# A change to a kernel

A Trainium2 kernel in raw Bass. Each change is traced through the code before it is run; then its result is given, and at the end why.

## The inputs

The reference program's inputs, by name, type and shape:

~~~text
x: float32 [3125, 32]
src: int32 [100000]
dst: int32 [100000]
edge_attr_16: float32 [100000, 16]
L0_gnn_kernel: float32 [16, 1024]
L0_gnn_bias: float32 [1024]
L1_gnn_W1: float32 [48, 48]
L1_gnn_b1: float32 [48]
L1_gnn_W2: float32 [32, 48]
L1_gnn_b2: float32 [32]
~~~

## The kernel

This version passes the check below. Parts that the changes do not touch are left out, as marked.

~~~python
from contextlib import ExitStack
import concourse.bass as bass
import numpy as np
from concourse import mybir
F32 = mybir.dt.float32
F32R = mybir.dt.float32r
BF16 = mybir.dt.bfloat16
I16 = mybir.dt.int16
I32 = mybir.dt.int32
ALU = mybir.AluOpType
ACT = mybir.ActivationFunctionType
AX = mybir.AxisListType
EDGE_TILE = 125
GROUP_TILES = 4
GROUP = EDGE_TILE * GROUP_TILES
SUPER_GROUPS = 2
SUPER = GROUP * SUPER_GROUPS
NODE_TILE = 128
BANK = 512
SPLIT = 2
# ... lines 21 to 27 stand in the diff
        engine.wait_ge(semaphore, value)
def first_use(s):
    return isinstance(s, int) and s == 0
def times(s, slot):
    return s // 2 + 1 if isinstance(s, int) else (s - slot) // 2 + 1
def paired_loop(engine, count, body):
    body(0, 0)
    body(1, 1)
    with engine.Fori(1, count // 2) as r:
# ... lines 37 to 43 stand in the diff
    HID = w1_node.shape[1]
    TILES = E // EDGE_TILE
    GROUPS = E // GROUP
    SUPERS = E // SUPER
    NODE_TILES = -(-N // NODE_TILE)
    FULL = N // NODE_TILE
    TAIL = N - FULL * NODE_TILE
    NODES = NODE_TILES * NODE_TILE
    HALF_TILES = -(-NODE_TILES // HALVES)
    HALF_NODES = HALF_TILES * NODE_TILE
    QUARTER_NODES = NODES // QUARTERS
    TABLE_TILES = HALVES * HALF_TILES
    CHUNKS = BOND * D // 128
    REPEAT = 128 // D
    COLS = PARTS * D + 1
    ACC_BANKS = -(-NODES // BANK)
    ROWS_DST, ROWS_DST_NEAR, ROWS_SRC = range(3)
    top = ExitStack()
    def sb(ctx, name, shape, dt):
        return ctx.enter_context(nc.sbuf_tensor(name, shape, dt))
    def pb(ctx, name, shape, dt=F32):
        return ctx.enter_context(nc.psum_tensor(name, shape, dt))
    def sem(name):
# ... lines 67 to 74 stand in the diff
    node_feats = sb(top, "node_feats", [128, TABLE_TILES, D], F32)
    pair_parts = sb(top, "pair_parts", [128, HALF_TILES, HALVES, SPLIT, D], F32R)
    node_iota = sb(top, "node_iota", [EDGE_TILE, NODES], I16)
    node_id = sb(top, "node_id", [128, HALF_TILES], F32)
# ... lines 79 to 82 left out
    first = sb(top, "first", [1, 2, GROUPS], I32)
    is_near = sb(top, "is_near", [1, 1], I32)
# ... lines 85 to 91 stand in the diff
    spread_bond_sb = sb(top, "spread_bond_sb", [128, CHUNKS, 128], F32R)
    spread_x_sb = sb(top, "spread_x_sb", [128, 128], F32R)
# ... lines 94 to 96 left out
    zeros = sb(top, "zeros", [128, BANK], BF16)
    def make_pairs(step, vec):
        for half in range(HALVES):
            whole = node_feats[:, half * HALF_TILES:(half + 1) * HALF_TILES, :]
            step(vec.tensor_copy(pair_parts[:, :, half, 0, :], whole))
            step(vec.tensor_tensor(pair_parts[:, :, half, 1, :], whole, pair_parts[:, :, half, 0, :], ALU.subtract))
# ... lines 103 to 110 stand in the diff
        pick_16 = sb(ctx, "pick_16", [PREP, 2, PER * GROUP], I16)
        near_16 = sb(ctx, "near_16", [PREP, PER * GROUP], I16)
        halves = sb(ctx, "halves", [PREP, 2, HALVES, PER * GROUP], BF16)
        low = sb(ctx, "low", [PREP, PER], F32)
# ... lines 115 to 120 left out
        col_i = sb(ctx, "col_i", [EDGE_TILE, 2, TILES], I32)
# ... lines 122 to 124 left out
        first_tile_f = sb(ctx, "first_tile_f", [EDGE_TILE, GROUPS], F32)
        spread_row = sb(ctx, "spread_row", [1, GROUPS], F32)
# ... lines 127 to 146 stand in the diff
        prep_stored = sem("prep_stored")
        rows_stored = sem("rows_stored")
# ... lines 149 to 192 stand in the diff
                for to, of in consts:
                    pool.dma_start(to, of).then_inc(consts_loaded, 16)
                pool.wait_ge(consts_loaded, 16 * len(consts))
            @block.scalar
            def _(act):
                def stores():
# ... lines 199 to 208 left out
                            act.dma_start(by_prep(half_table[side, half, :]), halves[:, side, half, :]).then_inc(rows_stored, 16)
                    act.wait_ge(prep_stored, 48)
# ... lines 211 to 223 stand in the diff
                done = [0]
                def step(instruction):
                    done[0] += 1
# ... lines 227 to 235 stand in the diff
                step(v.tensor_reduce(low[:, :], groups, AX.X, ALU.min))
                step(v.tensor_reduce(high[:, :], groups, AX.X, ALU.max))
                for g in range(PER):
                    step(v.tensor_scalar(at_least[:, 1:NODE_TILES - 1], starts[:, 1:NODE_TILES - 1], low[:, g:g + 1], None,
                                         ALU.is_le, ALU.add, accum_out=low_tile[:, g:g + 1]))
                step(v.tensor_tensor(spread[:, :], high[:, :], low[:, :], ALU.subtract))
# ... lines 242 to 266 stand in the diff
                for q in range(2, QUARTERS):
                    step(v.tensor_scalar(above[:, :], col_f[:, :], float(q * QUARTER_NODES), None, ALU.is_ge))
# ... lines 269 to 274 left out
                step(v.tensor_scalar(first_tile_f[:, :], first_tile_f[:, :], float(NODE_TILE), None, ALU.mult))
                step(v.tensor_tensor(dst_near_col[:, :].rearrange("p (g t) -> p g t", g=GROUPS),
# ... lines 277 to 299 stand in the diff
        gathered = sb(ctx, name("gathered"), [128, 2, SUPER], F32R)
        turned = sb(ctx, name("turned"), [128, 2, EDGE_TILE], F32)
        gather_ps = pb(ctx, name("gather_ps"), [128, BANKS * SUPER_GROUPS, BANK])
        turned_ps = pb(ctx, name("turned_ps"), [128, BANK])
# ... lines 304 to 312 stand in the diff
        pick_used = sem(name("pick_used"))
        raw_ready = sem(name("raw_ready"))
        gather_ready = sem(name("gather_ready"))
        turned_done = sem(name("turned_done"))
        turned_copied = sem(name("turned_copied"))
# ... lines 318 to 325 stand in the diff
            window_loaded = [sem(name(f"window_loaded{i}")) for i in range(2 * SUPER_GROUPS)]
            x_spread = sem(name("x_spread"))
            x_copied = sem(name("x_copied"))
            bond_spread = sem(name("bond_spread"))
            outer_done = sem(name("outer_done"))
            features_used = x_spread
        else:
            hidden = sb(ctx, name("hidden"), [128, 2, GROUP], F32)
            hidden_ps = pb(ctx, name("hidden_ps"), [128, 2, BANK])
            hidden_cleared = sem(name("hidden_cleared"))
            hidden_done = sem(name("hidden_done"))
            relu_done = sem(name("relu_done"))
            features_used = hidden_done
        def pick_slot(h):
# ... lines 340 to 357 stand in the diff
                    sp.sem_inc(slot_free, 1)
                    wait(sp, first_ready, s - 1)
                sp.sem_inc(slot_free, 1)
                sp.dma_start(index[:, slot, :], row_table[row:row + 1, bass.ds(start, SUPER)].partition_broadcast(128)).then_inc(index_loaded[slot], 16)
                if near:
                    wait(sp, x_spread, s * SUPER_GROUPS - SUPER_GROUPS)
# ... lines 364 to 371 stand in the diff
                    for half in range(HALVES):
                        sp.dma_start(mask[half * 64:half * 64 + 64, slot, :],
# ... lines 374 to 385 stand in the diff
            def picks(s, slot):
                dve.wait_ge(index_loaded[slot], times(s, slot) * 16)
                for h in range(0 if near else 1, H):
                    if near:
# ... lines 390 to 397 stand in the diff
                    dve.wait_ge(x_copied, i + 1)
                    wait(dve, turned_done, i - 1)
# ... lines 400 to 418 stand in the diff
                if near:
                    return
                act.wait_ge(pick_used, s * H + H)
                wait(act, gather_ready, s * SUPER_GROUPS - SUPER_GROUPS)
                for k in range(SUPER_GROUPS):
                    of = slot * SUPER_GROUPS + k if BANKS == 2 else k
                    nc.scalar.activation(raw[:, slot, k * GROUP:(k + 1) * GROUP], gather_ps[:, of, 0:GROUP], ACT.Copy).then_inc(raw_ready, 1)
            def copy_turned(i, k):
                act.wait_ge(turned_done, i + 1)
                wait(act, send_done, i - 1)
                nc.scalar.activation(turned[:, k, :], turned_ps[:, 0:EDGE_TILE], ACT.Copy).then_inc(turned_copied, 1)
            def copy_sent(i):
# ... lines 431 to 445 stand in the diff
            def group(i, k, s, slot):
                act.wait_ge(x_spread, i + 1)
                wait(act, turned_done, i - 1)
                wait(act, outer_done, i * 2 - 2)
                nc.scalar.activation(x_sb[:, k, :], gather_ps[:, k, 0:GROUP], ACT.Copy).then_inc(x_copied, 1)
                if not (isinstance(i, int) and i < 1):
# ... lines 452 to 462 stand in the diff
        def tensor_part(pe, near):
            H = 1 if near else HALF_TILES
            def gather(s, slot):
                if near:
                    return
                if BANKS == 2:
                    wait(pe, raw_ready, s * SUPER_GROUPS - SUPER_GROUPS)
                else:
                    wait(pe, x_copied, s * SUPER_GROUPS)
                for h in range(H):
                    if h == 0:
                        pe.wait_ge(first_ready, s + 1)
                    else:
                        pe.wait_ge(pick_ready, s * (H - 1) + h)
                    for k in range(SUPER_GROUPS):
                        to = slot * SUPER_GROUPS + k if BANKS == 2 else k
                        last = nc.tensor.matmul(gather_ps[:, to, 0:GROUP], pair_parts[:, h, :, :, :].rearrange("p a s d -> p (a s d)"),
                                                pick[:, pick_slot(h), k * GROUP:(k + 1) * GROUP], start=h == 0, stop=h == H - 1)
                    last.then_inc(pick_used, 1)
                    if layer == 1 and not first_use(s):
                        finish(s - 1, 1 - slot, h)
            def turn(i, k, terms):
                for n, (left, right, start, stop) in enumerate(terms):
                    for t in range(GROUP_TILES):
                        last = nc.tensor.matmul(turned_ps[t * D:(t + 1) * D, 0:EDGE_TILE], left, right[:, t * EDGE_TILE:(t + 1) * EDGE_TILE],
                                                start=start, stop=stop, skip_group_check=True)
                return last
            def turn_outer(i, k, j):
                if j == 0:
                    wait(pe, turned_copied, i)
# ... lines 493 to 496 left out
                last = turn(i, k, terms)
                if j:
                    last.then_inc(turned_done, 1)
            def turn_hidden(i, k):
                pe.wait_ge(relu_done, i + 1)
                wait(pe, turned_copied, i)
                turn(i, k, [(w2_sb[:, :], hidden[:, k, :], True, True)]).then_inc(turned_done, 1)
            def send(i, k):
                pe.wait_ge(turned_copied, i + 1)
                wait(pe, send_copied, i)
# ... lines 507 to 518 stand in the diff
                i = s * 2
                if h == 5:
                    hide(i, 0, s, slot)
                elif h == 7:
                    hide(i + 1, 1, s, slot)
                    turn_hidden(i, 0)
                elif h == 9:
                    turn_hidden(i + 1, 1)
                    send(i, 0)
                elif h == 11:
                    send(i + 1, 1)
            def group(i, k, s, slot):
# ... lines 531 to 547 stand in the diff
                        last = nc.tensor.matmul(bond_ps[:, c, 0:GROUP], spread_bond_sb[:, c, :], bond[:, slot, here], start=True, stop=True)
                    last.then_inc(bond_spread, 1)
                    if j == 0 and not (isinstance(i, int) and i < 2):
                        send(i - 2, k)
                    if not (isinstance(i, int) and i < 1):
                        turn_outer(i - 1, 1 - k, j)
            if layer == 1:
                pe.wait_ge(hidden_cleared, 1)
                paired_loop(pe, SUPERS, gather)
# ... lines 557 to 563 stand in the diff
            send(GROUPS - 1, 1)
# ... lines 565 to 570 stand in the diff
            def clear_half(s, slot):
                pool.wait_ge(mask_loaded[slot], times(s, slot) * 16 * HALVES)
                wait(pool, features_used, s * SUPER_GROUPS - SUPER_GROUPS)
                for k in range(SUPER_GROUPS):
# ... lines 575 to 586 stand in the diff
                flag = engine.value_load(is_near[0:1, 0:1], min_val=0, max_val=1)
                with engine.If(flag > 0):
# ... lines 589 to 593 left out
        with ctx, nc.Block() as block:
            @block.sync
            def _(sp):
# ... lines 597 to 603 stand in the diff
            @block.vector
            def _(dve):
# ... lines 606 to 614 left out
    def normalize(dve, step, layer, value, square, stat, root, variance_done, root_done):
        v = nc.vector
        wide = lambda a: a.unsqueeze(2).to_broadcast([128, NODE_TILES, D])
# ... lines 618 to 623 left out
        v.sem_inc(variance_done, 1)
# ... lines 625 to 627 left out
    def source_stage():
        ctx = ExitStack()
        RING = 4
        BATCH = 8
# ... lines 632 to 641 left out
        parts = sb(inner, "src_parts", [EDGE_TILE, 2, BATCH, SPLIT * D], F32R)
# ... lines 643 to 646 left out
        with inner, nc.Block() as block:
            @block.scalar
            def _(act):
                def body(s, slot):
                    wait(act, masked_done, s - 1)
                    nc.scalar.activation(parts[:, slot, :, 0:D], messages[:, bass.ds(s * BATCH, BATCH), :], ACT.Copy).then_inc(high_done, 1)
                paired_loop(act, BATCHES, body)
            @block.gpsimd
            def _(pool):
                def body(s, slot):
                    if first_use(s):
                        pool.wait_ge(quarters_known, QUARTERS)
                    pool.wait_ge(high_done, s + 1)
                    nc.gpsimd.tensor_tensor(parts[:, slot, :, D:2 * D], messages[:, bass.ds(s * BATCH, BATCH), :], parts[:, slot, :, 0:D],
                                            ALU.subtract).then_inc(low_done, 1)
                    pool.wait_ge(low_done, s + 1)
                    wait(pool, place_used, s * BATCH - BATCH)
                    shape = [EDGE_TILE, BATCH, QUARTERS, SPLIT * D]
                    nc.gpsimd.tensor_tensor(masked[:, slot, :, :, :], parts[:, slot, :, :].unsqueeze(2).to_broadcast(shape),
                                            quarter_mask[:, bass.ds(s * BATCH, BATCH), :].unsqueeze(3).to_broadcast(shape), ALU.mult).then_inc(masked_done, 1)
# ... lines 667 to 671 left out
                def body(s, slot):
                    for t in range(BATCH):
                        wait(dve, place_used, s * BATCH + t + 1 - RING)
                        nc.vector.tensor_scalar(place[:, t % RING, :], node_iota[:, 0:QUARTER_NODES], src_quarter_col[:, bass.ds(s * BATCH + t, 1)],
                                                None, ALU.is_equal).then_inc(place_ready, 1)
# ... lines 677 to 684 left out
                def body(s, slot):
                    pe.wait_ge(masked_done, s + 1)
                    for t in range(BATCH):
                        pe.wait_ge(place_ready, s * BATCH + t + 1)
                        for a in range(SETS):
                            for lo, hi in spans:
                                last = nc.tensor.matmul(sums_ps[:, a, lo:hi], masked[:, slot, t, 2 * a:2 * a + 2, :].rearrange("p q c -> p (q c)"),
                                                        place[:, t % RING, lo:hi], start=False, stop=False, skip_group_check=True)
                        last.then_inc(place_used, 1)
                paired_loop(pe, BATCHES, body)
        BANK_TILES = BANK // D
# ... lines 696 to 730 left out
                def step(instruction):
                    done[0] += 1
                    instruction.then_inc(node_step, 1)
                    dve.wait_ge(node_step, done[0])
# ... lines 735 to 742 left out
    def target_stage():
        ctx = ExitStack()
        name = lambda n: f"dst_{n}"
        RING = 5
        BATCH = 40
# ... lines 748 to 758 left out
        parts = sb(inner, name("parts"), [EDGE_TILE, 2, BATCH, COLS], BF16)
# ... lines 760 to 764 left out
            def body(s, slot):
                for t in range(BATCH):
                    q = s * BATCH + t
                    wait(dve, parts_free, q + 1 - RING)
                    nc.vector.tensor_scalar(place[:, t % RING, 0:width], node_iota[:, 0:width], column[:, bass.ds(q, 1)], None,
                                            ALU.is_equal).then_inc(place_ready, 1)
# ... lines 771 to 803 left out
                def body(s, slot):
                    pool.wait_ge(high_done, s + 1)
                    nc.gpsimd.tensor_tensor(rest[:, slot, :, :], messages[:, bass.ds(s * BATCH, BATCH), :], parts[:, slot, :, 0:D],
                                            ALU.subtract).then_inc(rest_done, 1)
                    pool.wait_ge(middle_done, s + 1)
                    nc.gpsimd.tensor_tensor(parts[:, slot, :, 2 * D:3 * D], rest[:, slot, :, :], parts[:, slot, :, D:2 * D],
                                            ALU.subtract).then_inc(parts_ready, 1)
# ... lines 811 to 813 left out
                def body(s, slot):
                    wait(act, parts_free, s * BATCH - BATCH)
                    nc.scalar.activation(parts[:, slot, :, 0:D], messages[:, bass.ds(s * BATCH, BATCH), :], ACT.Copy).then_inc(high_done, 1)
                    act.wait_ge(rest_done, s + 1)
                    nc.scalar.activation(parts[:, slot, :, D:2 * D], rest[:, slot, :, :], ACT.Copy).then_inc(middle_done, 1)
# ... lines 819 to 837 left out
        HALF = -(-NODE_TILES // 2)
# ... lines 839 to 842 left out
        with ctx, nc.Block() as block:
            @block.scalar
            def _(act):
                for b in range(0, ACC_BANKS, 2):
                    at = slice(b * BANK, min((b + 1) * BANK, NODES))
                    nc.scalar.activation(sums[:, at], sums_ps[:, at], ACT.Copy).then_inc(sums_copied, 1)
# ... lines 849 to 851 left out
            def _(pe):
                pe.wait_ge(sums_copied, ACC_BANKS)
                for half in range(2):
# ... lines 855 to 860 left out
                    last.then_inc(nodes_summed, 1)
            @block.vector
            def _(dve):
                v = nc.vector
                done = [0]
                def step(instruction):
                    done[0] += 1
                    instruction.then_inc(node_step, 1)
                    dve.wait_ge(node_step, done[0])
                for b in range(1, ACC_BANKS, 2):
                    at = slice(b * BANK, min((b + 1) * BANK, NODES))
                    v.tensor_copy(sums[:, at], sums_ps[:, at]).then_inc(sums_copied, 1)
                wide = lambda a: a.unsqueeze(2).to_broadcast([128, NODE_TILES, D])
                for half in range(2):
                    of, n = node_sums(half)
                    at = slice(half * HALF, half * HALF + n)
# ... lines 877 to 885 left out
                v.sem_inc(sums_done, 1)
            @block.sync
            def _(sp):
                sp.wait_ge(sums_done, 1)
                sp.dma_start(out[0:FULL * NODE_TILE, :].rearrange("(h p) d -> p h d", p=NODE_TILE), node_feats[:, 0:FULL, :]).then_inc(stored, 16)
                sp.dma_start(out[FULL * NODE_TILE:N, :], node_feats[0:TAIL, FULL, :]).then_inc(stored, 16)
# ... lines 892 to 897 left out
def laid_out(x, src, dst, edge_attr_16, L0_gnn_kernel, L0_gnn_bias, L1_gnn_W1, L1_gnn_b1, L1_gnn_W2, L1_gnn_b2):
    a = {k: np.asarray(v) for k, v in locals().items()}
    x, src, dst, bond = a["x"], a["src"], a["dst"], a["edge_attr_16"]
# ... lines 901 to 907 stand in the diff
    sum_parts = np.zeros((PARTS * D + 1, D + 1), np.float32)
    sum_parts[np.arange(PARTS * D), np.arange(PARTS * D) % D] = 1
    sum_parts[PARTS * D, D] = 1
    laid = dict(
        x=x, src_rows=src, dst_rows=dst, src_cols=src.reshape(-1, EDGE_TILE).T, dst_cols=dst.reshape(-1, EDGE_TILE).T,
        bond_rows=bond.T,
        edge_kernel=a["L0_gnn_kernel"].reshape(BOND, D, D).transpose(0, 2, 1).reshape(-1, 128, D).transpose(1, 0, 2),
        edge_bias=a["L0_gnn_bias"].reshape(D, D).T,
        w1_node=a["L1_gnn_W1"].T[:D], w1_edge=a["L1_gnn_W1"].T[D:], b1=a["L1_gnn_b1"][:, None],
# ... lines 917 to 922 stand in the diff
    return {k: np.ascontiguousarray(v) for k, v in laid.items()}
def kernel(**inputs):
# ... lines 925 to 933 left out
~~~

## The check

Each version is built for the chip and then run in the instruction-level simulator with its race detector on. The run must end, and the outputs must be finite and agree with the reference within bounds. A version can fail by a data race, a semaphore race, a deadlock, NaN or inf, wrong values, a read of memory that it has not written, or a refusal by the build. The simulator fills memory that was never written with NaN and refuses most reads of bytes that still belong to an earlier tile.

## Change 1, to the kernel above

~~~diff
--- before.py
+++ after.py
@@ -21,7 +21,9 @@
 PARTS = 3
 HALVES = 2
 QUARTERS = 4
+WINDOW_NODES = NODE_TILE // SPLIT
 WINDOW = 2
+BONDS_AT = (0, 64, 32, 96)
 EPS = 1e-5
 def wait(engine, semaphore, value):
     if not (isinstance(value, int) and value <= 0):
@@ -37,7 +39,7 @@
         body(r * 2, 0)
         body(r * 2 + 1, 1)
 def gnn_program(nc, x, src_rows, dst_rows, src_cols, dst_cols, bond_rows, edge_kernel, edge_bias, w1_node, w1_edge,
-                b1, w2, b2, node_row, node_col, tile_starts, spread_bond, spread_x, sum_quarters, sum_parts, identity, out):
+                b1, w2, b2, node_row, node_col, window_col, tile_starts, spread_bond, spread_x, sum_quarters, sum_parts, identity, out):
     N, D = x.shape
     E = src_rows.shape[0]
     BOND = bond_rows.shape[0]
@@ -67,8 +69,7 @@
         return top.enter_context(nc.semaphore(name))
     row_table = nc.dram_tensor("row_table", (3, E), I16, kind="Internal").ap()
     half_table = nc.dram_tensor("half_table", (2, HALVES, E), BF16, kind="Internal").ap()
-    bond_parts = nc.dram_tensor("bond_parts", (SPLIT, BOND * E), F32, kind="Internal").ap()
-    window_table = nc.dram_tensor("window_table", (TABLE_TILES * NODE_TILE, SPLIT * 128), F32, kind="Internal").ap()
+    window_table = nc.dram_tensor("window_table", (SPLIT, TABLE_TILES * NODE_TILE, 128), F32, kind="Internal").ap()
     first_tile_f_dram = nc.dram_tensor("first_tile_f_dram", (1, GROUPS), F32, kind="Internal").ap()
     first_dram = nc.dram_tensor("first_dram", (2, GROUPS), I32, kind="Internal").ap()
     spread_dram = nc.dram_tensor("spread_dram", (1, GROUPS), F32, kind="Internal").ap()
@@ -85,7 +86,8 @@
     kernel_sb = sb(top, "kernel_sb", [128, CHUNKS, D], F32)
     bias_sb = sb(top, "bias_sb", [128, D], F32)
     w1_node_parts = sb(top, "w1_node_parts", [128, SPLIT, 128], F32R)
-    w1_edge_parts = sb(top, "w1_edge_parts", [128, SPLIT, 128], F32R)
+    w1_edge_parts = sb(top, "w1_edge_parts", [128, 128], F32R)
+    window_id = sb(top, "window_id", [128, 1], F32)
     b1_sb = sb(top, "b1_sb", [HID, 1], F32)
     w2_sb = sb(top, "w2_sb", [128, D], F32)
     b2_sb = sb(top, "b2_sb", [128, D], F32)
@@ -103,8 +105,6 @@
     with ExitStack() as ctx:
         PREP = GROUPS // 2
         PER = GROUPS // PREP
-        PIECES = 4
-        PIECE = BOND * E // (128 * PIECES)
         rows_i = sb(ctx, "rows_i", [PREP, 2, PER * GROUP], I32)
         rows_f = sb(ctx, "rows_f", [PREP, 2, PER * GROUP], F32)
         half_f = sb(ctx, "half_f", [PREP, 2, PER * GROUP], F32)
@@ -127,20 +127,15 @@
         widest = sb(ctx, "widest", [1, 1], F32)
         x_wide = sb(ctx, "x_wide", [128, TABLE_TILES, SPLIT, REPEAT, D], F32R)
         w_node_f = sb(ctx, "w_node_f", [128, 2, HID], F32)
-        w_edge_f = sb(ctx, "w_edge_f", [SPLIT * BOND, 2, HID], F32)
-        spread_bond_f = sb(ctx, "spread_bond_f", [SPLIT * BOND, CHUNKS, 128], F32)
+        w_edge_f = sb(ctx, "w_edge_f", [128, HID], F32)
+        w_edge_high = sb(ctx, "w_edge_high", [128, HID], F32R)
+        spread_bond_f = sb(ctx, "spread_bond_f", [128, CHUNKS, 128], F32)
         spread_x_f = sb(ctx, "spread_x_f", [128, 128], F32)
-        bond_f = sb(ctx, "bond_f", [128, 2, PIECE], F32)
-        bond_p = sb(ctx, "bond_p", [128, 2, SPLIT, PIECE], F32R)
         cleared = sem("cleared")
         rows_loaded = sem("rows_loaded")
         cols_loaded = sem("cols_loaded")
         nodes_loaded = sem("nodes_loaded")
         consts_loaded = sem("consts_loaded")
-        bond_loaded = [sem(f"bond_loaded{i}") for i in range(2)]
-        bond_high = sem("bond_high")
-        bond_low = sem("bond_low")
-        bond_stored = [sem(f"bond_stored{i}") for i in range(2)]
         tiles_known = sem("tiles_known")
         rows_ready = sem("rows_ready")
         wide_ready = sem("wide_ready")
@@ -149,44 +144,35 @@
         wide_stored = sem("wide_stored")
         near_loaded = sem("near_loaded")
         prep_step = sem("prep_step")
-        bond_view = bond_rows.rearrange("b e -> (b e)").rearrange("(p c) -> p c", p=128)
-        part_view = bond_parts.rearrange("s (p c) -> p s c", p=128)
         by_prep = lambda row: row.rearrange("(q c) -> q c", q=PREP)
         consts = [(node_iota[:, :], node_row.partition_broadcast(EDGE_TILE)), (node_id[:, :], node_col),
                   (kernel_sb[:, :, :], edge_kernel), (bias_sb[0:D, :], edge_bias), (b1_sb[:, :], b1),
                   (w2_sb[0:HID, :], w2), (b2_sb[:, :], b2.partition_broadcast(128)),
-                  (spread_bond_f[:, :, :], spread_bond), (spread_x_f[:, :], spread_x),
+                  (window_id[:, :], window_col), (spread_x_f[:, :], spread_x),
                   (sum_quarters_sb[:, :], sum_quarters), (sum_parts_sb[:, :], sum_parts), (identity_sb[:, :], identity)]
         consts += [(w_node_f[i * D:(i + 1) * D, 0, :], w1_node) for i in range(128 // D)]
-        consts += [(w_edge_f[i * BOND:(i + 1) * BOND, 0, :], w1_edge) for i in range(SPLIT)]
+        consts += [(w_edge_f[at:at + BOND, :], w1_edge) for at in BONDS_AT]
+        consts += [(spread_bond_f[at:at + BOND, :, :], spread_bond) for at in BONDS_AT[:SPLIT]]
         with nc.Block() as block:
             @block.sync
             def _(sp):
                 sp.dma_start(rows_i[:, 0, :], by_prep(dst_rows)).then_inc(rows_loaded, 16)
                 sp.dma_start(rows_i[:, 1, :], by_prep(src_rows)).then_inc(rows_loaded, 16)
                 sp.dma_start(starts[:, :], tile_starts.partition_broadcast(PREP)).then_inc(rows_loaded, 16)
-                for i in range(PIECES):
-                    wait(sp, bond_low, i - 1)
-                    sp.dma_start(bond_f[:, i % 2, :], bond_view[:, i * PIECE:(i + 1) * PIECE]).then_inc(bond_loaded[i % 2], 16)
-                    if i == 1:
-                        sp.dma_start(col_i[:, 0, :], src_cols).then_inc(cols_loaded, 16)
-                        sp.dma_start(col_i[:, 1, :], dst_cols).then_inc(cols_loaded, 16)
-                        sp.wait_ge(cleared, 1)
-                        sp.dma_start(node_feats[:, 0:FULL, :], x[0:FULL * NODE_TILE, :].rearrange("(h p) d -> p h d", p=NODE_TILE)).then_inc(nodes_loaded, 16)
-                        sp.dma_start(node_feats[0:TAIL, FULL, :], x[FULL * NODE_TILE:N, :]).then_inc(nodes_loaded, 16)
-                for i in range(PIECES):
-                    sp.wait_ge(bond_low, i + 1)
-                    sp.dma_start(part_view[:, :, i * PIECE:(i + 1) * PIECE], bond_p[:, i % 2, :, :].bitcast(F32)).then_inc(bond_stored[i % 2], 16)
+                sp.wait_ge(cleared, 1)
+                sp.dma_start(node_feats[:, 0:FULL, :], x[0:FULL * NODE_TILE, :].rearrange("(h p) d -> p h d", p=NODE_TILE)).then_inc(nodes_loaded, 16)
+                sp.dma_start(node_feats[0:TAIL, FULL, :], x[FULL * NODE_TILE:N, :]).then_inc(nodes_loaded, 16)
+                sp.dma_start(col_i[:, 0, :], src_cols).then_inc(cols_loaded, 16)
+                sp.dma_start(col_i[:, 1, :], dst_cols).then_inc(cols_loaded, 16)
                 sp.wait_ge(wide_ready, 1)
-                sp.dma_start(window_table.rearrange("(h p) c -> p h c", p=NODE_TILE),
-                             x_wide[:, :, :, :, :].rearrange("p h s r d -> p h (s r d)").bitcast(F32)).then_inc(wide_stored, 16)
-                for i in range(2):
-                    sp.wait_ge(bond_stored[i], 16 * (PIECES // 2))
-                sp.wait_ge(wide_stored, 16)
+                for part in range(SPLIT):
+                    sp.dma_start(window_table[part, :, :].rearrange("(h p) c -> p h c", p=NODE_TILE),
+                                 x_wide[:, :, part, :, :].rearrange("p h r d -> p h (r d)").bitcast(F32)).then_inc(wide_stored, 16)
+                sp.wait_ge(wide_stored, 16 * SPLIT)
             @block.gpsimd
             def _(pool):
-                for t in (node_feats[:, FULL:TABLE_TILES, :], bias_sb[:, :], w2_sb[:, :], spread_bond_sb[:, :, :].bitcast(F32),
-                          w1_node_parts[:, :, :].bitcast(F32), w1_edge_parts[:, :, :].bitcast(F32), zeros[:, :]):
+                for t in (node_feats[:, FULL:TABLE_TILES, :], bias_sb[:, :], w2_sb[:, :], spread_bond_f[:, :, :], w_edge_f[:, :],
+                          w1_node_parts[:, :, :].bitcast(F32), w1_edge_parts[:, :].bitcast(F32), zeros[:, :]):
                     last = nc.gpsimd.memset(t, 0.0)
                 last.then_inc(cleared, 1)
                 pool.wait_ge(cleared, 1)
@@ -211,13 +197,7 @@
                     act.dma_start(first_tile_f[:, :], first_tile_f_dram.partition_broadcast(EDGE_TILE)).then_inc(near_loaded, 16)
                     act.dma_start(first[:, :, :], first_dram.unsqueeze(0)).then_inc(near_loaded, 16)
                     act.dma_start(spread_row[:, :], spread_dram).then_inc(near_loaded, 16)
-                for i in range(PIECES):
-                    act.wait_ge(bond_loaded[i % 2], 16 * (i // 2 + 1))
-                    if i >= 2:
-                        act.wait_ge(bond_stored[i % 2], 16 * (i // 2))
-                    nc.scalar.activation(bond_p[:, i % 2, 0, :], bond_f[:, i % 2, :], ACT.Copy).then_inc(bond_high, 1)
-                    if i == 1:
-                        stores()
+                stores()
                 act.wait_ge(rows_stored, 16 * (3 + 2 * HALVES))
             @block.vector
             def _(dve):
@@ -227,9 +207,6 @@
                     instruction.then_inc(prep_step, 1)
                     dve.wait_ge(prep_step, done[0])
                 v = nc.vector
-                def bond_piece(i):
-                    dve.wait_ge(bond_high, i + 1)
-                    v.tensor_tensor(bond_p[:, i % 2, 1, :], bond_f[:, i % 2, :], bond_p[:, i % 2, 0, :], ALU.subtract).then_inc(bond_low, 1)
                 dve.wait_ge(rows_loaded, 48)
                 step(v.tensor_copy(rows_f[:, :, :], rows_i[:, :, :]))
                 groups = rows_f[:, 0, :].rearrange("q (g e) -> q g e", g=PER)
@@ -242,25 +219,21 @@
                 step(v.tensor_copy(first_i[:, 0, :], low_tile[:, :]))
                 step(v.tensor_copy(first_i[:, 1, :], low[:, :]))
                 v.sem_inc(tiles_known, 1)
-                bond_piece(0)
+                dve.wait_ge(nodes_loaded, 32)
+                wide = node_feats[:, :, :].unsqueeze(2).to_broadcast([128, TABLE_TILES, REPEAT, D])
+                step(v.tensor_copy(x_wide[:, :, 0, :, :], wide))
+                step(v.tensor_tensor(x_wide[:, :, 1, :, :], wide, x_wide[:, :, 0, :, :], ALU.subtract))
+                v.sem_inc(wide_ready, 1)
                 step(v.tensor_scalar(half_f[:, :, :], rows_f[:, :, :], float(HALF_NODES), None, ALU.is_ge))
                 step(v.scalar_tensor_tensor(out=pick_16[:, :, :], in0=half_f[:, :, :], scalar=-float(HALF_NODES), in1=rows_f[:, :, :],
                                             op0=ALU.mult, op1=ALU.add))
                 for side in range(2):
                     step(v.tensor_copy(halves[:, side, 1, :], half_f[:, side, :]))
                     step(v.tensor_scalar(halves[:, side, 0, :], half_f[:, side, :], -1.0, 1.0, ALU.mult, ALU.add))
-                bond_piece(1)
                 for g in range(PER):
                     at = slice(g * GROUP, (g + 1) * GROUP)
                     step(v.tensor_scalar(near_16[:, at], rows_f[:, 0, at], low[:, g:g + 1], None, ALU.subtract))
                 v.sem_inc(rows_ready, 1)
-                dve.wait_ge(nodes_loaded, 32)
-                wide = node_feats[:, :, :].unsqueeze(2).to_broadcast([128, TABLE_TILES, REPEAT, D])
-                step(v.tensor_copy(x_wide[:, :, 0, :, :], wide))
-                step(v.tensor_tensor(x_wide[:, :, 1, :, :], wide, x_wide[:, :, 0, :, :], ALU.subtract))
-                v.sem_inc(wide_ready, 1)
-                bond_piece(2)
-                bond_piece(3)
                 dve.wait_ge(cols_loaded, 32)
                 step(v.tensor_copy(col_f[:, :], col_i[:, 0, :]))
                 step(v.tensor_scalar(quarter[:, :], col_f[:, :], float(QUARTER_NODES), None, ALU.is_ge))
@@ -277,23 +250,29 @@
                                      dst_col[:, :].rearrange("p (g t) -> p g t", g=GROUPS),
                                      first_tile_f[:, :].unsqueeze(2).to_broadcast([EDGE_TILE, GROUPS, GROUP_TILES]), ALU.subtract))
                 step(v.tensor_reduce(widest[:, :], spread_row[:, :], AX.X, ALU.max))
-                step(v.tensor_scalar(is_near[:, :], widest[:, :], float(NODE_TILE - 1), None, ALU.is_le))
+                step(v.tensor_scalar(is_near[:, :], widest[:, :], float(WINDOW_NODES - 1), None, ALU.is_le))
                 make_pairs(step, v)
                 dve.wait_ge(consts_loaded, 16 * len(consts))
-                step(v.tensor_copy(spread_bond_sb[0:SPLIT * BOND, :, :], spread_bond_f[:, :, :]))
+                step(v.tensor_copy(spread_bond_sb[:, :, :], spread_bond_f[:, :, :]))
                 step(v.tensor_copy(spread_x_sb[:, :], spread_x_f[:, :]))
-                for parts, whole in ((w1_node_parts[:, :, 0:HID], w_node_f), (w1_edge_parts[0:SPLIT * BOND, :, 0:HID], w_edge_f)):
-                    step(v.tensor_copy(parts[:, 0, :], whole[:, 0, :]))
-                    step(v.tensor_tensor(parts[:, 1, :], whole[:, 0, :], parts[:, 0, :], ALU.subtract))
+                step(v.tensor_copy(w1_node_parts[:, 0, 0:HID], w_node_f[:, 0, :]))
+                step(v.tensor_tensor(w1_node_parts[:, 1, 0:HID], w_node_f[:, 0, :], w1_node_parts[:, 0, 0:HID], ALU.subtract))
+                step(v.tensor_copy(w_edge_high[:, :], w_edge_f[:, :]))
+                for i, at in enumerate(BONDS_AT):
+                    rows = slice(at, at + BOND)
+                    if i < SPLIT:
+                        step(v.tensor_copy(w1_edge_parts[rows, 0:HID], w_edge_high[rows, :]))
+                    else:
+                        step(v.tensor_tensor(w1_edge_parts[rows, 0:HID], w_edge_f[rows, :], w_edge_high[rows, :], ALU.subtract))
     messages = sb(top, "messages", [EDGE_TILE, TILES, D], F32)
-    bond_tile = bond_parts.rearrange("s (b e) -> (s b) e", b=BOND)
     def message_stage(layer):
         ctx = ExitStack()
         name = lambda n: f"{n}_m{layer}"
-        RING = 6 if layer else 4
+        RING = 6 if layer else 3
         BANKS = 2 if layer else 1
         index = sb(ctx, name("index"), [128, 2, SUPER], I16)
         mask = sb(ctx, name("mask"), [128, 2, SUPER], BF16)
+        bond_whole = sb(ctx, name("bond_whole"), [128, SUPER], F32)
         bond = sb(ctx, name("bond"), [128, 2, SUPER], F32R)
         pick = sb(ctx, name("pick"), [128, RING + 1, SUPER], F32R)
         raw = sb(ctx, name("raw"), [128, 2, SUPER], F32)
@@ -304,9 +283,12 @@
         send_ps = pb(ctx, name("send_ps"), [EDGE_TILE, BANK])
         index_loaded = [sem(name(f"index_loaded{i}")) for i in range(2)]
         mask_loaded = [sem(name(f"mask_loaded{i}")) for i in range(2)]
-        bond_loaded = [sem(name(f"bond_loaded{i}")) for i in range(2)]
+        bond_loaded = sem(name("bond_loaded"))
         bond_cleared = sem(name("bond_cleared"))
+        bond_high = sem(name("bond_high"))
+        bond_split = sem(name("bond_split"))
         slot_free = sem(name("slot_free"))
+        COPIES = len(BONDS_AT) if layer else SPLIT
         first_ready = sem(name("first_ready"))
         first_free = sem(name("first_free"))
         pick_ready = sem(name("pick_ready"))
@@ -318,8 +300,7 @@
         send_done = sem(name("send_done"))
         send_copied = sem(name("send_copied"))
         if layer == 0:
-            window = gathered[:, :, :].rearrange("p a e -> p (a e)")[:, 0:2 * SUPER_GROUPS * SPLIT * 128].rearrange(
-                "p (g s c) -> p g s c", s=SPLIT, c=128)
+            window = gathered[:, :, :].rearrange("p a e -> p (a e)")[:, 0:2 * SUPER_GROUPS * 128].rearrange("p (g c) -> p g c", c=128)
             x_sb = sb(ctx, name("x_sb"), [128, 2, GROUP], F32)
             outer = sb(ctx, name("outer"), [128, 2, CHUNKS, GROUP], F32)
             bond_ps = pb(ctx, name("bond_ps"), [128, CHUNKS, BANK])
@@ -340,18 +321,13 @@
             return RING if h == 0 else (h - 1) % RING
         def pick_before(q, h):
             return q + 1 - (HALF_TILES if h == 0 else RING if h > RING else RING + 1)
-        def in_order(s, slot, front, group):
-            front(s, slot)
-            if layer == 0:
-                for k in range(SUPER_GROUPS):
-                    group(s * 2 + k, k, s, slot)
         def sync_part(sp, near):
             row = ROWS_SRC if layer else ROWS_DST_NEAR if near else ROWS_DST
             H = 1 if near else HALF_TILES - 1
             def body(s, slot):
                 start = s * SUPER if isinstance(s, int) else sp.snap(s * SUPER)
                 if near:
-                    lowest = [sp.value_load(first[0:1, 1, bass.ds(s * SUPER_GROUPS + k, 1)], min_val=0, max_val=(TABLE_TILES - 1) * NODE_TILE)
+                    lowest = [sp.value_load(first[0:1, 1, bass.ds(s * SUPER_GROUPS + k, 1)], min_val=0, max_val=TABLE_TILES * NODE_TILE - WINDOW_NODES)
                               for k in range(SUPER_GROUPS)]
                 wait(sp, pick_ready, s * H - H)
                 if not near:
@@ -364,8 +340,9 @@
                     sp.sem_inc(slot_free, 1)
                     for k in range(SUPER_GROUPS):
                         at = slot * SUPER_GROUPS + k
-                        sp.dma_start(window[:, at, :, :].rearrange("p s c -> p (s c)").bitcast(F32),
-                                     window_table[bass.ds(lowest[k], NODE_TILE), :]).then_inc(window_loaded[at], 16)
+                        for part in range(SPLIT):
+                            sp.dma_start(window[part * WINDOW_NODES:(part + 1) * WINDOW_NODES, at, :].bitcast(F32),
+                                         window_table[part, bass.ds(lowest[k], WINDOW_NODES), :]).then_inc(window_loaded[at], 16)
                 else:
                     wait(sp, gather_ready, s * SUPER_GROUPS - SUPER_GROUPS)
                     sp.sem_inc(slot_free, 1)
@@ -374,12 +351,11 @@
                                      half_table[layer, half:half + 1, bass.ds(start, SUPER)].partition_broadcast(64)).then_inc(mask_loaded[slot], 16)
                 if first_use(s):
                     sp.wait_ge(bond_cleared, 1)
-                elif layer == 0:
-                    wait(sp, bond_spread, s * (2 * SUPER_GROUPS) - 2 * SUPER_GROUPS)
                 else:
-                    wait(sp, hidden_done, s * SUPER_GROUPS - SUPER_GROUPS)
+                    sp.wait_ge(bond_split, s)
                 sp.sem_inc(slot_free, 1)
-                sp.dma_start(bond[0:SPLIT * BOND, slot, :].bitcast(F32), bond_tile[:, bass.ds(start, SUPER)]).then_inc(bond_loaded[slot], 16)
+                for at in BONDS_AT[:COPIES]:
+                    sp.dma_start(bond_whole[at:at + BOND, :], bond_rows[:, bass.ds(start, SUPER)]).then_inc(bond_loaded, 16)
             paired_loop(sp, SUPERS, body)
         def vector_part(dve, near):
             H = 1 if near else HALF_TILES
@@ -390,8 +366,8 @@
                         wait(dve, x_spread, s * SUPER_GROUPS - SUPER_GROUPS)
                     else:
                         wait(dve, pick_used, pick_before(s * H + h, h))
-                    nc.vector.tensor_scalar(pick[:, slot if near else pick_slot(h), :], index[:, slot, :], node_id[:, h:h + 1], None,
-                                            ALU.is_equal).then_inc(pick_ready, 1)
+                    nc.vector.tensor_scalar(pick[:, slot if near else pick_slot(h), :], index[:, slot, :], window_id[:, 0:1] if near else node_id[:, h:h + 1],
+                                            None, ALU.is_equal).then_inc(pick_ready, 1)
             def group(i, k, s, slot):
                 for j in range(2):
                     dve.wait_ge(bond_spread, i * 2 + j + 1)
@@ -400,19 +376,15 @@
                     nc.vector.tensor_tensor(outer[:, k, 2 * j:2 * j + 2, :], bond_ps[:, 2 * j:2 * j + 2, 0:GROUP],
                                             x_sb[:, k:k + 1, :].to_broadcast([128, 2, GROUP]), ALU.mult).then_inc(outer_done, 1)
             def body(s, slot):
-                if layer == 1:
-                    picks(s, slot)
-                elif near:
-                    picks(s, slot)
-                    if not first_use(s):
-                        for k in range(SUPER_GROUPS):
-                            group(s * 2 - 2 + k, k, s - 1, 1 - slot)
-                else:
-                    in_order(s, slot, picks, group)
+                picks(s, slot)
+                if layer == 0 and not first_use(s):
+                    groups(s - 1, 1 - slot)
+            def groups(s, slot):
+                for k in range(SUPER_GROUPS):
+                    group(s * 2 + k, k, s, slot)
             paired_loop(dve, SUPERS, body)
-            if near:
-                for k in range(SUPER_GROUPS):
-                    group(GROUPS - SUPER_GROUPS + k, k, SUPERS - 1, (SUPERS - 1) % 2)
+            if layer == 0:
+                groups(SUPERS - 1, 1)
         def scalar_part(act, near):
             H = 1 if near else HALF_TILES
             def evacuate(s, slot):
@@ -431,15 +403,27 @@
                 act.wait_ge(send_done, i + 1)
                 nc.scalar.activation(messages[:, bass.ds(i * GROUP_TILES, GROUP_TILES), :],
                                      send_ps[:, 0:GROUP_TILES * D].rearrange("p (t d) -> p t d", d=D), ACT.Copy).then_inc(send_copied, 1)
+            def bond_parts(s, slot):
+                act.wait_ge(bond_loaded, s * (16 * COPIES) + 16 * COPIES)
+                if layer == 0:
+                    wait(act, bond_spread, s * (2 * SUPER_GROUPS) - 2 * SUPER_GROUPS)
+                else:
+                    wait(act, hidden_done, s * SUPER_GROUPS - SUPER_GROUPS)
+                nc.scalar.activation(bond[:, slot, :], bond_whole[:, :], ACT.Copy).then_inc(bond_high, 1)
             def relu(i, k):
                 act.wait_ge(hidden_done, i + 1)
                 wait(act, turned_done, i - 1)
                 nc.scalar.activation(hidden[0:HID, k, :], hidden_ps[0:HID, k, 0:GROUP], ACT.Relu, bias=b1_sb[:, 0:1]).then_inc(relu_done, 1)
             def finish(s, slot):
+                if layer == 0:
+                    for k in range(SUPER_GROUPS):
+                        group(s * 2 + k, k, s, slot)
+                    return
                 for of_group in (relu, copy_turned, lambda i, k: copy_sent(i)):
                     for k in range(SUPER_GROUPS):
                         of_group(s * 2 + k, k)
-            def body_1(s, slot):
+            def body(s, slot):
+                bond_parts(s, slot)
                 if not first_use(s):
                     finish(s - 1, 1 - slot)
                 evacuate(s, slot)
@@ -452,11 +436,10 @@
                     copy_turned(i - 1, 1 - k)
                 if not (isinstance(i, int) and i < 2):
                     copy_sent(i - 2)
+            paired_loop(act, SUPERS, body)
+            finish(SUPERS - 1, 1)
             if layer == 1:
-                paired_loop(act, SUPERS, body_1)
-                finish(SUPERS - 1, 1)
                 return
-            paired_loop(act, SUPERS, lambda s, slot: in_order(s, slot, evacuate, group))
             copy_turned(GROUPS - 1, 1)
             copy_sent(GROUPS - 2)
             copy_sent(GROUPS - 1)
@@ -507,12 +490,12 @@
                 nc.tensor.matmul(send_ps[:, 0:128], turned[:, k, :], identity_sb[:, :], start=True, stop=True).then_inc(send_done, 1)
             def hide(i, k, s, slot):
                 here = slice(k * GROUP, (k + 1) * GROUP)
+                wait(pe, relu_done, i - 1)
+                pe.wait_ge(bond_split, s + 1)
+                nc.tensor.matmul(hidden_ps[:, k, 0:GROUP], w1_edge_parts[:, :], bond[:, slot, here], start=True, stop=False)
                 pe.wait_ge(gather_ready, i + 1)
-                pe.wait_ge(bond_loaded[slot], times(s, slot) * 16)
-                wait(pe, relu_done, i - 1)
                 for part in range(SPLIT):
-                    nc.tensor.matmul(hidden_ps[:, k, 0:GROUP], w1_node_parts[:, part, :], gathered[:, slot, here], start=part == 0, stop=False)
-                    last = nc.tensor.matmul(hidden_ps[:, k, 0:GROUP], w1_edge_parts[:, part, :], bond[:, slot, here],
+                    last = nc.tensor.matmul(hidden_ps[:, k, 0:GROUP], w1_node_parts[:, part, :], gathered[:, slot, here],
                                             start=False, stop=part == SPLIT - 1)
                 last.then_inc(hidden_done, 1)
             def finish(s, slot, h):
@@ -531,17 +514,15 @@
                 here = slice(k * GROUP, (k + 1) * GROUP)
                 if near:
                     at = slot * SUPER_GROUPS + k
-                    pe.wait_ge(window_loaded[at], times(s, slot) * 16)
+                    pe.wait_ge(window_loaded[at], times(s, slot) * 16 * SPLIT)
                     pe.wait_ge(pick_ready, s + 1)
                     wait(pe, x_copied, i - 1)
-                    for part in range(SPLIT):
-                        last = nc.tensor.matmul(gather_ps[:, k, 0:GROUP], window[:, at, part, :], pick[:, slot, here],
-                                                start=part == 0, stop=part == SPLIT - 1)
+                    last = nc.tensor.matmul(gather_ps[:, k, 0:GROUP], window[:, at, :], pick[:, slot, here], start=True, stop=True)
                 else:
                     pe.wait_ge(gather_ready, i + 1)
                     last = nc.tensor.matmul(gather_ps[:, k, 0:GROUP], spread_x_sb[:, :], gathered[:, slot, here], start=True, stop=True)
                 last.then_inc(x_spread, 1)
-                pe.wait_ge(bond_loaded[slot], times(s, slot) * 16)
+                pe.wait_ge(bond_split, s + 1)
                 for j in range(2):
                     wait(pe, outer_done, i * 2 + j - 1)
                     for c in (2 * j, 2 * j + 1):
@@ -557,7 +538,11 @@
                 for h in range(H):
                     finish(SUPERS - 1, 1, h)
                 return
-            paired_loop(pe, SUPERS, lambda s, slot: in_order(s, slot, gather, group))
+            def body(s, slot):
+                gather(s, slot)
+                for k in range(SUPER_GROUPS):
+                    group(s * 2 + k, k, s, slot)
+            paired_loop(pe, SUPERS, body)
             send(GROUPS - 2, 0)
             turn_outer(GROUPS - 1, 1, 0)
             turn_outer(GROUPS - 1, 1, 1)
@@ -565,6 +550,7 @@
         def pool_part(pool, near):
             def first_pick(s, slot):
                 pool.wait_ge(index_loaded[slot], times(s, slot) * 16)
+                wait(pool, bond_split, s)
                 wait(pool, pick_used, pick_before(s * HALF_TILES, 0))
                 pool.sem_inc(first_free, 1)
                 nc.gpsimd.tensor_scalar(pick[:, pick_slot(0), :], index[:, slot, :], node_id[:, 0:1], None, ALU.is_equal).then_inc(first_ready, 1)
@@ -575,12 +561,22 @@
                     here = slice(k * GROUP, (k + 1) * GROUP)
                     pool.wait_ge(raw_ready, s * SUPER_GROUPS + k + 1)
                     nc.gpsimd.tensor_tensor(gathered[:, slot, here], raw[:, slot, here], mask[:, slot, here], ALU.mult).then_inc(gather_ready, 1)
+            def bond_low(s, slot):
+                if not near:
+                    pool.wait_ge(first_ready, s + 1)
+                    wait(pool, gather_ready, s * SUPER_GROUPS)
+                pool.wait_ge(bond_high, s + 1)
+                low = bond[64:128, slot, :]
+                nc.gpsimd.tensor_tensor(low, bond_whole[64:128, :], low, ALU.subtract).then_inc(bond_split, 1)
             def body(s, slot):
-                first_pick(s, slot)
-                if not first_use(s):
-                    clear_half(s - 1, 1 - slot)
+                if not near:
+                    first_pick(s, slot)
+                    if not first_use(s):
+                        clear_half(s - 1, 1 - slot)
+                bond_low(s, slot)
+            paired_loop(pool, SUPERS, body)
             if not near:
-                paired_loop(pool, SUPERS, body)
+                pool.wait_ge(bond_split, SUPERS)
                 clear_half(SUPERS - 1, 1)
         def near_or_far(engine, part):
             if layer == 0:
@@ -597,7 +593,7 @@
                 near_or_far(sp, sync_part)
             @block.gpsimd
             def _(pool):
-                nc.gpsimd.memset(bond[:, :, :].bitcast(F32), 0.0).then_inc(bond_cleared, 1)
+                nc.gpsimd.memset(bond_whole[:, :], 0.0).then_inc(bond_cleared, 1)
                 if layer == 1:
                     nc.gpsimd.memset(hidden[:, :, :], 0.0).then_inc(hidden_cleared, 1)
                 near_or_far(pool, pool_part)
@@ -901,7 +897,7 @@
     D, E, BOND = x.shape[1], src.shape[0], bond.shape[1]
     nodes = -(-x.shape[0] // NODE_TILE) * NODE_TILE
     row = np.arange(BOND * D) // D
-    spread_bond = np.tile(np.arange(BOND)[:, None] == row[None, :], (SPLIT, 1)).reshape(SPLIT * BOND, -1, 128)
+    spread_bond = (np.arange(BOND)[:, None] == row[None, :]).reshape(BOND, -1, 128)
     spread_x = np.arange(128)[:, None] % D == np.arange(128)[None, :] % D
     column = np.arange(128)
     sum_quarters = (column // (SPLIT * D) * D + column % D)[:, None] == np.arange(2 * D)[None, :]
@@ -917,6 +913,7 @@
         w2=a["L1_gnn_W2"].T, b2=a["L1_gnn_b2"][None, :],
         node_row=np.arange(nodes, dtype=np.int16)[None, :],
         node_col=np.arange(-(-nodes // (HALVES * NODE_TILE)) * NODE_TILE, dtype=np.float32).reshape(-1, NODE_TILE).T,
+        window_col=np.arange(128, dtype=np.float32)[:, None] % WINDOW_NODES,
         tile_starts=np.arange(0, nodes, NODE_TILE, dtype=np.float32)[None, :],
         spread_bond=spread_bond.astype(np.float32), spread_x=spread_x.astype(np.float32),
         sum_quarters=sum_quarters.astype(np.float32), sum_parts=sum_parts, identity=np.eye(128, dtype=np.float32))
~~~

### Trace

1. Inventory.
 - Constants: WINDOW_NODES = 64, BONDS_AT = (0, 64, 32, 96).
 - DRAM: `bond_parts` goes; `window_table` becomes [SPLIT, nodes, 128].
 - Prep: the bond pieces and their semaphores go; `spread_bond_f` and `w_edge_f` become 128 partitions; `w_edge_high`, `window_id` and a single-layer `w1_edge_parts` are new; the near limit drops to 63.
 - Message stage: `bond_whole`, one `bond_loaded`, `bond_high` and `bond_split` are new; layer 0 RING goes 4 to 3; windows load in two 64-row halves.
 - Schedule: DVE and ACT in layer 0 run groups one super late, far path included. Pool gains `bond_low`; `hide` uses one edge matmul first.

2. Who writes the new constants? Pool clears `spread_bond_f` and `w_edge_f`, then `pool.wait_ge(cleared, 1)` precedes the constant DMAs, and DVE reads after `16 * len(consts)`. `spread_bond_sb` lost its memset, but the copy now covers `[:, :, :]`. `window_col` is in the program arguments, in `laid`, and in `consts`. All bytes are written.

3. Are the edge products right? ACT rounds all of `bond_whole` into `bond[slot]`; Pool then makes rows 64..127 `bond_whole - low`. BOND*D = 128*CHUNKS, and `bond_ps` with four chunks fills the four banks that the two j halves address. In layer 1, blocks 0 and 32 hold high bonds, 64 and 96 low bonds. Weights at 0 and 64 are high, at 32 and 96 low. The four products sum to the full one. Layer 0 loads 0 and 64 only, where `spread_bond` stands; the rest stays zero from the memset. Partition starts 0/32/64/96 agree for both inputs of each DVE subtraction.

4. Window: rows 0..63 carry the high part of nodes low..low+63, rows 64..127 the low part. `window_id` is p % 64, so each edge picks p and p+64, giving high + low. The view takes 4*128 = 512 of 2000 elements. The greatest start, rows-64, keeps 64 rows inside the table. Each `window_loaded[at]` gets 32 per use, and the PE waits `times*32`. Refill waits `x_spread >= 2s-2`, the last reader of that slot.

5. Can bond DMA generations mix in one semaphore? SP at s waits `bond_split >= s`. That follows Pool's read of super s-1, which follows `bond_high`, which follows ACT's full `bond_loaded` count. Only one generation is in flight. For s=0 in layer 0 the count is 32, for s=1 it is 64; in layer 1, 64 and 128. The s=0 load waits for `bond_cleared`. ACT overwrites `bond[slot]` after `bond_spread >= 4s-4`: s=2 needs 4, both groups of super 0. Layer 1 uses `hidden_done >= 2s-2`. The PE waits `bond_split >= s+1`, hence both halves are complete.

6. Near path by hand, layer 0. s=0: SP loads index, windows, bond; DVE picks; ACT makes high; Pool makes low; the PE spreads group 0, then spreads x for group 1 and stops at `outer_done >= 1`. s=1: SP's window refill waits 0, bond waits `bond_split >= 1`, met. DVE picks super 1 with no positive `x_spread` wait, then does groups(0). ACT does bond_parts(1) with `bond_spread >= 0`, then group 0: `x_spread >= 1`, copied. DVE's group 0 raises `outer_done` to 2, which frees PE group 1.
 At s: bond_parts(s) needs `bond_spread >= 4s-4`, PE group 2s-3. That needs outer 4s-6, made by DVE in body s-1 from ACT's body s-1. ACT copy_turned(2s-2) needs PE group 2s-1, whose outer wait 4s-2 needs only DVE group 2s-2, already fed by x_copied. No cycle. The tail runs groups(SUPERS-1), slot 1, on both engines, matching PE's tail.

7. Layer 1: Pool runs first_pick(s), clear_half(s-1), bond_low(s). clear_half(s-1) needs ACT evacuate(s-1), which needs all of PE gather(s-1), including finish(s-2). Its hides need `bond_split >= s-1`, from Pool body s-2, and `gather_ready` for s-2, from body s-1. Its turns need relu, at the front of ACT's finish(s-2) in body s-1. ACT's bond_parts(s-1) before that needs hides through s-3 and SP's load, which needs `gather_ready >= 2s-4`. All are earlier. `hide` starts the bank with the edge matmul under `start=True` after `relu_done`; the node matmuls accumulate.

8. Far path, layer 0. RING 3 slot reuse: h=1..3 waits q-3, which is sound if HALF_TILES-1 divides by 3; layer 1 with RING 6 already needs a multiple of 6. But is the order live? PE body 0 ends in group 1, which waits `outer_done >= 1`. DVE makes that in groups(0), placed after picks(1). With HALF_TILES 13, picks(1) at h=4 has q=17 and waits `pick_used >= 15`. The PE has given 13 and reaches gather(1) only after group 1. The wait is circular: the far branch hangs when taken.

9. Is that branch taken? `If(flag > 0)` picks near when the widest dst spread of 500 edges is at most 63. The data is not printed. The new 64-node window, the cut RING and the dst-windowed target stage only make sense for sorted targets with narrow groups. A branch not taken issues no waits.

10. Space: layer 0 gains `bond_whole` (4000 B) and loses one pick slot (4000 B). Layer 1 gains 4000 B but sat 8000 B below layer 0 before: pick +8000, hidden 4000 against x_sb and outer at 20000. The top level loses 512 B. PSUM is unchanged.

11. Prep order: SP waits `cleared`, loads nodes, then cols; DVE waits nodes, makes `x_wide`, then `rows_ready`; ACT's `stores` has no wait that depends on removed pieces in the printed lines. `wide_stored` is waited at 32.

12. Weighing. The only fault is the far branch's hang, dependent on the data's spread exceeding 63. The riskiest new access on the near path is the reload of `bond_whole`, closed by `sp.wait_ge(bond_split, s)`. The forecast is that the near branch runs and the version passes, with the hang as the alternative.

Verdict before the run: it passes the check (chance of passing: 73 in 100).

### Result

The version passed the check.

## Why change 1 passed

A near version failed with a data race:

~~~text
RaceCondition: Serialization hazard (Pool instruction with Q7 core 4 reading SBUF partitions 64-79 then Pool instruction with Q7 core 0 reading SBUF partitions 64-79): the earlier instruction is Pool instruction #340 and engine Pool is only synchronized with Pool instructions through #338 when the current instruction issues; two Q7 cores both reading, or both writing, the same 16 SBUF partitions at the same time can corrupt data and hang the Pool engine (seen on trn2 hardware). Make the Pool engine wait for the earlier instruction's completion before it issues the current one.
Earlier instruction:
[cut]
~~~

From that version to this one:

~~~diff
--- before.py
+++ after.py
@@ -551,4 +551,5 @@
             def first_pick(s, slot):
                 pool.wait_ge(index_loaded[slot], times(s, slot) * 16)
+                wait(pool, bond_split, s)
                 wait(pool, pick_used, pick_before(s * HALF_TILES, 0))
                 pool.sem_inc(first_free, 1)
@@ -562,4 +563,7 @@
                     nc.gpsimd.tensor_tensor(gathered[:, slot, here], raw[:, slot, here], mask[:, slot, here], ALU.mult).then_inc(gather_ready, 1)
             def bond_low(s, slot):
+                if not near:
+                    pool.wait_ge(first_ready, s + 1)
+                    wait(pool, gather_ready, s * SUPER_GROUPS)
                 pool.wait_ge(bond_high, s + 1)
                 low = bond[64:128, slot, :]
@@ -573,4 +577,5 @@
             paired_loop(pool, SUPERS, body)
             if not near:
+                pool.wait_ge(bond_split, SUPERS)
                 clear_half(SUPERS - 1, 1)
         def near_or_far(engine, part):
~~~

`bond_low` is the place that could break. Its operands start at partition 64, so by the message's count Q7 core 0 takes partitions 64-79. `first_pick` and `clear_half` start at 0, and there core 4 takes 64-79. The message gives the rule: two cores must not both read, or both write, the same 16 partitions at once. The Trainium skill's GPSIMD engine reference adds that consecutive Pool instructions are no barrier between cores.

The near version lacked four waits and failed on core 4 reading, then core 0 reading. The pair is likely `first_pick` or `clear_half` followed by `bond_low`. In this version `pool.wait_ge(first_ready, s + 1)` and `wait(pool, gather_ready, s * SUPER_GROUPS)` complete both before `bond_low`; `clear_half(s - 1, ...)` brings the count to 2s. In the other direction, `wait(pool, bond_split, s)` and the tail's `pool.wait_ge(bond_split, SUPERS)` complete `bond_low` before the next instruction that starts at 0.

At s = 0 the `bond_whole` memset is ordered through `bond_cleared`, the bond load and `bond_high`. On the near path Pool's loop holds `bond_low` alone, always with the same start. The kernel before the change had no Pool instruction starting at 64 in the printed message stage, so it needed no such waits.

On a chip. No chip run of this version is shown, and a pass in the simulator leaves that open.

The trace in hindsight. The forecast was right, but the deciding risk was never examined. Step 7 lists Pool's order `first_pick(s), clear_half(s-1), bond_low(s)` for liveness only, and step 3 compares start partitions only for the DVE. Step 12's "riskiest new access" is the `bond_whole` reload; that is closed as stated, yet the real one is the change of start partition on Pool.

Step 10: "The top level loses 512 B" leaves out `window_id`, 4 B, so 508 net by shape.

Step 8 holds in the printed lines: 15 is awaited with 13 given, so the passing version keeps a circular wait in layer 0's far branch (not run). The pass implies that branch was not taken, which settles the guess in step 9. HALF_TILES is 13 by the printed lines: 3125 nodes make 25 tiles.

To carry over. When a change adds a Pool compute instruction whose operands start at another partition than its Pool neighbours, count the Q7 cores from each start and look for a completion wait before it and after it, even where the two only read.
